# A change to a kernel

A Trainium2 kernel in raw Bass. Each change is traced through the code before it is run; then its result is given, and at the end why.

## The inputs

From the reference program:

~~~python
kernel_name = 'mk_conv_attn_hybrid_d2_conv_nhwc256_r2_813df9'
~~~

The reference program's inputs, by name, type and shape:

~~~text
x: float32 [2, 32, 32, 128]
L0_conv_qkv_w: float32 [128, 384]
L0_conv_qkv_b: float32 [384]
L0_conv_rpb: float32 [8, 13, 13]
L0_conv_proj_w: float32 [128, 128]
L0_conv_proj_b: float32 [128]
L0_conv_g1_w: float32 [128, 32]
L0_conv_g1_b: float32 [32]
L0_conv_g2_w: float32 [32, 1]
L0_conv_g2_b: float32 [1]
L0_conv_ln_g: float32 [128]
L0_conv_ln_b: float32 [128]
L1_attn_Wt: float32 [128, 32]
L1_attn_Wx: float32 [128, 32]
L1_attn_bh: float32 [32]
L1_attn_Wa: float32 [32, 1]
L1_attn_ba: float32 [1]
L1_ffn_gate_w: float32 [128, 8]
L1_ffn_gate_b: float32 [8]
L1_ffn_w1: float32 [8, 128, 512]
L1_ffn_b1: float32 [8, 512]
L1_ffn_w2: float32 [8, 512, 128]
L1_ffn_b2: float32 [8, 128]
~~~

## The kernel

This version passes the check below. Parts that the changes do not touch are left out, as marked.

~~~python
from contextlib import ExitStack
import numpy as np
import concourse.bass as bass
from concourse import mybir
F32 = mybir.dt.float32
I32 = mybir.dt.int32
U32 = mybir.dt.uint32
ALU = mybir.AluOpType
ACT = mybir.ActivationFunctionType
AX = mybir.AxisListType.X
P = 128
B, HT, WD, C = 2, 32, 32, 128
NT = B * HT * WD
L = HT * WD
ROWS = P // WD
NB = NT // P
BPI = NB // B
KW_ = 7
HALO = KW_ // 2
NH, HD = 8, 16
HP = 32
NG = 4
TOP, INNER, BOTTOM = range(3)
KEY_ROWS = (ROWS + 4, ROWS + 2 * HALO, ROWS + 4)
KEYS = tuple(rows * WD for rows in KEY_ROWS)
KMAX = KEYS[INNER]
CHUNKS = tuple(-(-k // P) for k in KEYS)
PW = CHUNKS[INNER] * P
# ... lines 29 to 35 stand in the diff
GH = C // 4
QPG = P // U
CH = 8
NE, FF = 8, 512
FC = FF // P
# ... lines 41 to 45 left out
HL = L // 2
BPH = BPI // 2
T = NB * CH
BIG = 1e30
FLT_MAX = float(np.finfo(np.float32).max)
SCALE = float(HD) ** -0.5
# ... lines 52 to 62 left out
def kind_of(j):
    return TOP if j % BPI == 0 else BOTTOM if j % BPI == BPI - 1 else INNER
# ... lines 65 to 71 left out
def chunks_before(rho):
    return sum(CHUNKS[kind_of(p // 2)] for p in range(rho))
# ... lines 74 to 81 left out
class Chain:
    def __init__(self, eng, sem):
        self.eng, self.sem, self.n = eng, sem, 0
    def __call__(self, instruction):
        self.n += 1
        instruction.then_inc(self.sem, 1)
        self.eng.wait_ge(self.sem, self.n)
    def end(self):
        self.eng.sem_clear(self.sem)
# ... lines 91 to 100 left out
def rsqrt_one(nc, link, y, half, w):
    link(nc.vector.tensor_scalar(w.bitcast(I32), half.bitcast(I32), 1, None, ALU.arith_shift_right))
    link(nc.vector.tensor_scalar(y.bitcast(I32), w.bitcast(I32), -1.0, float(0x5F3759DF - (1 << 22) - (1 << 31)), ALU.mult, ALU.add))
# ... lines 104 to 113 stand in the diff
        self.last = first + units - 1
GROUPS = []
# ... lines 116 to 122 left out
FINAL = {g.block: n for n, g in enumerate(GROUPS) if g.half != 0}
PEND = [GROUPS[FINAL[p]].last for p in range(NB)]
# ... lines 125 to 132 left out
def sums_at(t):
    img, keys_3 = T // 2, project_step(NB - 1) + 9
    gate = lambda u: -10 if u < 4 * BPH else KEYS_1 if u < img else KEYS_2 if u < img + 4 * BPH else keys_3
    return [u for u in range(T) if max(u - DEPTH + 1, gate(u)) == t]
def leasts_before(n):
    return n if GROUPS[n].half is None or (n and GROUPS[n - 1].half is None) else n - 1
# ... lines 139 to 154 stand in the diff
    return next((rho for rho in range(RS, NR) if step(rho) == t), None)
def block_at(t, step):
    return next((j for j in range(BS, NB) if step(j) == t), None)
def turn_at(t):
    return next(((rho, c) for rho in range(RS, NR) for c in range(CHUNKS[kind_of(rho // 2)])
                 if turn_step(rho, c) == t), None)
def query_block(t, phase):
    return next((p for p in range(NB) if PEND[p] + 1 + phase == t), None)
def group_end(t):
    return next((n for n, g in enumerate(GROUPS) if g.last + 1 == t), None)
# ... lines 165 to 180 stand in the diff
            return ctx.enter_context(nc.sbuf_tensor(name, shape, dt))
        def sem(name):
            return ctx.enter_context(nc.semaphore(name))
        cst = sb("cst", [P, CST_COLS])
        def c_(name, lo=0, hi=None):
            a, b = CST[name]
            return cst[:, a + lo:(a + hi if hi is not None else b)]
        xT = sb("xT", [P, NT])
        x_one = sb("x_one", [P, NB, C + 1])
        x_all = x_one[:, :, 0:C]
# ... lines 191 to 208 left out
        o += TILES * C
        high, low, fill, good = (front[:, o + i * 3 * C:o + (i + 1) * 3 * C].rearrange("p (n c) -> p n c", n=3)
# ... lines 211 to 224 stand in the diff
        w1 = back[:, 0:NE * FF].rearrange("p (e f) -> p e f", e=NE)
        w2 = back[:, NE * FF:2 * NE * FF].rearrange("p (e c d) -> p e c d", e=NE, c=FC)
        o = 2 * NE * FF
        b2w = back[:, o:o + TILES * C].rearrange("p (n c) -> p n c", n=TILES)
        o += TILES * C
# ... lines 230 to 236 stand in the diff
        gt = sb("gt", [P, NB])
        k4 = sb("k4", [P, NT])
        q4 = sb("q4", [P, B * L // QPG])
# ... lines 240 to 242 left out
        nmh = sb("nmh", [P, BPH])
        nml = sb("nml", [P, 1])
        nmin = sb("nmin", [P, 1])
# ... lines 246 to 271 left out
        ps = ctx.enter_context(nc.psum_tensor("ps", [P, 8 * 512], F32))
        def bank(i, lo=0, hi=512):
# ... lines 274 to 280 stand in the diff
        gz_done, gt_ready = sem("gz_done"), sem("gt_ready")
        s_done, n_ready, p_ready, pt_done = sem("s_done"), sem("n_ready"), sem("p_ready"), sem("pt_done")
        ptd_ready, pta_ready, pv_done = sem("ptd_ready"), sem("pta_ready"), sem("pv_done")
        ots_ready, z_done, rz_ready, zt_done = sem("ots_ready"), sem("z_done"), sem("rz_ready"), sem("zt_done")
        otn_ready, proj_done, y_ready = sem("otn_ready"), sem("proj_done"), sem("y_ready")
        pair_done = sem("pair_done")
        turn_done, turn_copied = sem("turn_done"), sem("turn_copied")
        sixth_done, sixth_read = sem("sixth_done"), sem("sixth_read")
        misc_done, misc_read, scratch_read = sem("misc_done"), sem("misc_read"), sem("scratch_read")
        ln_scale, ln_rows, ln_last = sem("ln_scale"), sem("ln_rows"), sem("ln_last")
        t_ready = [sem(f"t_ready{i}") for i in range(4)]
        tT_done, tT_ready = sem("tT_done"), sem("tT_ready")
        k4_done, k4_ready, q4_done, q4_ready = sem("k4_done"), sem("k4_ready"), sem("q4_done"), sem("q4_ready")
        pool_sums, dve_sums, h_ready, h_used = sem("pool_sums"), sem("dve_sums"), sem("h_ready"), sem("h_used")
        least_ready, pm_ready = sem("least_ready"), sem("pm_ready")
        xn_ready, oh_ready, slot_ready = sem("xn_ready"), sem("oh_ready"), sem("slot_ready")
        blank_ready, blank_st, ld_b2 = sem("blank_ready"), sem("blank_st"), sem("ld_b2")
        t2_st = [sem(f"t2_st{i}") for i in range(2)]
        scattered = [sem(f"scattered{i}") for i in range(2)]
        ld_xe, ld_xr = [sem(f"ld_xe{i}") for i in range(4)], [sem(f"ld_xr{i}") for i in range(2)]
        xeT_done, xeT_ready = sem("xeT_done"), sem("xeT_ready")
        w1_done, h_out = sem("w1_done"), sem("h_out")
        w2_done, ye_ready, y_out = sem("w2_done"), sem("ye_ready"), sem("y_out")
# ... lines 304 to 312 stand in the diff
        def act_turned(rho, c):
            return chunks_before(rho) - rho + (1 if c == 0 else 2)
        def turn_bank(rho, c):
            return 4 + (chunks_before(rho) + c) % 2
        def probs_before(rho, c):
# ... lines 318 to 324 stand in the diff
        NEW_KEYS = [0, 4 * BPH, T // 2, T // 2 + 4 * BPH]
# ... lines 326 to 339 left out
        def _(sp):
# ... lines 341 to 362 stand in the diff
                    sp.dma_start(b2w, b2_d.rearrange("p (n c) -> p n c", n=TILES)).then_inc(ld_b2, 16)
                store(i)
            sp.wait_ge(h_used, T)
            for i in range(2):
                sp.wait_ge(scattered[i], 16 * NB // 2)
            def fetch(to, lo, hi, c0, c1, done):
                src = xbuf_d[lo * P:hi * P, c0:c1].rearrange("(n p) c -> p n c", p=P)
                sp.dma_start(to[:, lo:hi, :], src).then_inc(done, 16)
# ... lines 371 to 376 left out
            sp.wait_ge(out_st, 16 * TILES)
            for i in range(2):
                sp.wait_ge(t2_st[i], 16 * NB // 2)
        @block.gpsimd
        def _(pool):
# ... lines 382 to 418 left out
            def key_query_sums(u):
                g = GROUPS[GROUP_AT[u]]
                img, half = g.block // BPI, g.half
                if u >= DEPTH:
                    pool.wait_ge(h_used, u - DEPTH + 1)
                if u in NEW_KEYS:
                    pool.wait_ge(k4_ready, 1 + NEW_KEYS.index(u))
                    pool.wait_ge(q4_ready, 1 + NEW_KEYS.index(u))
# ... lines 427 to 433 left out
            def scatter(i):
# ... lines 435 to 437 left out
                nc.gpsimd.indirect_dma_start(xbuf_d, bass.IndirectOffsetOnAxis(ap=slots[i % 2][:, :], axis=0),
# ... lines 439 to 454 stand in the diff
                if t == middle + 5:
# ... lines 456 to 489 left out
        def _(pe):
# ... lines 491 to 530 left out
            def score_pair(rho, pair):
                pe.wait_ge(n_ready, NG * rho + 2 * pair)
# ... lines 533 to 535 left out
            def turn_probs(rho, c):
                j, r = divmod(rho, 2)
                if c == 0:
                    pe.wait_ge(p_ready, NG * (rho + 1))
                if c >= 2:
                    pe.wait_ge(pta_ready, act_turned(rho, 0))
                elif rho:
                    past = CHUNKS[kind_of((rho - 1) // 2)] - 2 + c
                    if past == 1:
                        pe.wait_ge(ptd_ready, rho)
                    else:
# ... lines 547 to 553 stand in the diff
                    pe.wait_ge(p_ready, NG * (rho + 1))
# ... lines 555 to 561 stand in the diff
                j, r = divmod(rho, 2)
                chunks = CHUNKS[kind_of(j)]
                for c in range(chunks):
                    for g in range(NG):
# ... lines 566 to 569 left out
            def values(rho):
                pe.wait_ge(ptd_ready, rho + 1)
                pe.wait_ge(pta_ready, act_turned(rho, 0 if CHUNKS[kind_of(rho // 2)] == 2 else 2))
# ... lines 573 to 589 left out
            def sums(j):
                pe.wait_ge(ots_ready, j + 1)
                if j:
                    pe.wait_ge(y_ready, j)
# ... lines 594 to 597 left out
            def misc_free(t):
                if misc_uses(t):
                    pe.wait_ge(misc_read, misc_uses(t))
                if scales_before(t):
                    pe.wait_ge(scratch_read, scales_before(t))
            def sums_late(t, j):
                pe.wait_ge(sixth_read, sixth_reads(values_step(2 * j + 1)) + 1)
                if j == BS:
                    pe.wait_ge(y_ready, BS)
                else:
                    misc_free(t)
                head_sums(j).then_inc(misc_done, 1)
            def spread_sums(j):
                for r in range(2):
                    last = nc.tensor.transpose(bank(7, (r + 1) * P, (r + 2) * P),
                                               rzx[j % 2][:, r * P:(r + 1) * P], c_("ident"))
# ... lines 614 to 617 left out
            def spread_late(t, j):
                pe.wait_ge(rz_ready, j + 1)
                misc_free(t)
                spread_sums(j).then_inc(misc_done, 1)
# ... lines 622 to 628 left out
                project_heads(j).then_inc(proj_done, 1)
# ... lines 630 to 635 stand in the diff
            pe.wait_ge(q_ready, 4)
# ... lines 637 to 647 left out
            for rho in range(RS):
# ... lines 649 to 653 left out
                    values(rho - 1)
# ... lines 655 to 685 stand in the diff
                if half == 0:
                    pe.wait_ge(h_ready, t + 1)
                    if t == 0:
                        pe.wait_ge(q4_ready, 1)
# ... lines 690 to 692 left out
                for at, _, keys, _, row, c in (tiles if keys_whole(t) else tiles[half * QPG:(half + 1) * QPG]):
                    to, at = (half, at + half * HL) if keys_whole(t) else (g.block % 2, at)
# ... lines 695 to 718 left out
                nc.tensor.transpose(bank(7, 3 * P, 4 * P), rec[p % 2][:, 0:C], c_("ident")).then_inc(misc_done, 1)
            def logits(t, p):
                misc_free(t)
                nc.tensor.matmul(bank(7, NH, NH + NE), xnT[:, :], c_("gate"), start=True, stop=True).then_inc(misc_done, 1)
            def counts(t, p):
# ... lines 724 to 727 left out
                nc.tensor.matmul(at, ones[:, :], osum[:, :], start=False, stop=True).then_inc(misc_done, 1)
            def keep_clock(n):
                for _ in range(n):
                    nc.tensor.matmul(bank(3, 0, P), c_("ident"), c_("tri"), start=True, stop=True)
            for t in range(begin(RS), END):
                rho = round_at(t, begin)
                if rho is not None:
                    if rho == RPI:
                        pe.wait_ge(q_ready, 8)
                        pe.wait_ge(k_ready, 4)
                    if rho == RPI + 2:
                        pe.wait_ge(q4_ready, 2)
                    if rho == NR - 1:
                        pe.wait_ge(tT_ready, 3)
                    score_pair(rho, 0)
                rho = round_at(t - 1, begin)
                if rho is not None:
                    score_pair(rho, 1)
                if t == begin(RS):
# ... lines 747 to 757 stand in the diff
                if t == ENTRY:
                    pe.wait_ge(n_ready, NG * RPI)
# ... lines 760 to 770 left out
                if t in ROWS_STEPS:
                    pe.wait_ge(turn_copied, turn_uses(t))
                    value_rows(3 + ROWS_STEPS.index(t), 4).then_inc(turn_done, 1)
# ... lines 774 to 779 left out
                j = block_at(t, project_step)
                if j is not None:
                    project_late(t, j)
                if t == KEYS_1:
                    pe.wait_ge(n_ready, NG * (RPI + 2))
                    turn_tokens(1, 2)
                    query_columns(1, 3)
                    pe.wait_ge(dve_sums, NEW_KEYS[1])
                    key_half(1, 5)
                if t == TOKENS_2:
                    pe.wait_ge(n_ready, NG * (NR - 1))
                    turn_tokens(2, 3)
                if t == KEYS_2:
                    pe.wait_ge(n_ready, NG * NR)
                    key_half(2, 2)
                    query_columns(2, 3)
                if t == late_rows + 7:
                    pe.wait_ge(q4_ready, 3)
                    turn_tokens(3, 3)
                if t == late_rows + 8:
                    query_columns(3, 3)
# ... lines 801 to 818 stand in the diff
                    energies(t, 0)
                if turn_at(t):
                    turn_probs_late(*turn_at(t))
# ... lines 822 to 828 stand in the diff
            def turn_slots(q):
# ... lines 830 to 846 left out
            def second_product(e):
                pe.wait_ge(h_out, FC * (e + 1))
                for k, row, at, n in parts_of(e):
                    to = slot_bank(k)
# ... lines 851 to 868 left out
        def _(act):
            act.wait_ge(small_ready, 1)
            def query_rows(img, i, r, frm):
                act.wait_ge(q_done, 4 * img + 2 * i + r + 1)
                nc.scalar.activation(q_par[r][:, i * 512:(i + 1) * 512], bank(frm), ACT.Identity,
                                     bias=sbq[:, r:r + 1], scale=SCALE).then_inc(q_ready, 1)
            def soften(rho, gs):
                j, r = divmod(rho, 2)
# ... lines 877 to 883 stand in the diff
                if c == 0 and rho >= 2:
# ... lines 885 to 891 left out
            def tokens_out(half, frm):
                act.wait_ge(tT_done, half + 1)
                nc.scalar.activation(xT[:, half * 512:(half + 1) * 512], bank(frm), ACT.Copy).then_inc(tT_ready, 1)
            def keys_out(half, frm):
                act.wait_ge(k4_done, half + 1)
                nc.scalar.activation(k4[:, half * 512:(half + 1) * 512], bank(frm), ACT.Copy).then_inc(k4_ready, 1)
# ... lines 898 to 903 left out
            nc.scalar.activation(g1, bank(7), ACT.Relu, bias=c_("bg1")).then_inc(g1_ready, 1)
            for rho in range(RS):
                if rho >= 2 and rho % 2 == 0:
                    heads_out((rho - 2) // 2)
                if rho == 0:
                    act.wait_ge(gz_done, 1)
                    nc.scalar.activation(gt[:, :].rearrange("p (g k) -> p k g", g=NG),
                                         bank(7, 0, NB).rearrange("p (k g) -> p k g", g=NG), ACT.Tanh,
                                         bias=hg2b[:, :], scale=0.5).then_inc(gt_ready, 1)
# ... lines 913 to 923 stand in the diff
                nc.scalar.activation(ring[t % DEPTH], ring[t % DEPTH], ACT.Tanh).then_inc(h_ready, 1)
            def soften_main(p):
                act.wait_ge(least_ready, FINAL[p] + 1)
                lo = 0
                if GROUPS[FINAL[p]].half is not None:
                    lo = HL
                    nc.scalar.activation(pm[:, 0:HL], pmh[:, p % BPI, :], ACT.Exp, bias=nmin[:, :], scale=-1.0)
                nc.scalar.activation(pm[:, lo:L], pm[:, lo:L], ACT.Exp, bias=nmin[:, :], scale=-1.0).then_inc(pm_ready, 1)
# ... lines 932 to 952 stand in the diff
                    n, at = (3 - i) * P, (5 * q + 3 * i) * P
                    nc.scalar.activation(xeT[:, at:at + n], bank(4 + i, 0, n), ACT.Copy).then_inc(xeT_ready, 1)
            def rectified(e):
                if e >= 2:
                    act.wait_ge(w2_done, (e - 2) // 2 * 5 + (2 if e % 2 == 0 else 5))
                for c in range(FC):
                    act.wait_ge(w1_done, FC * e + c + 1)
                    nc.scalar.activation(h[e % 2][:, c, :], bank(c, 0, CAP), ACT.Relu,
                                         bias=c_("b1", e * FC + c, e * FC + c + 1)).then_inc(h_out, 1)
            def gate_exps(half):
                act.wait_ge(ld_xr[half], 16)
                nc.scalar.activation(lge[:, half * 10:(half + 1) * 10, :], xr[:, half * 10:(half + 1) * 10, C:C + NE],
                                     ACT.Exp).then_inc(ge_ready, 1)
# ... lines 966 to 976 left out
        def _(dve):
# ... lines 978 to 982 left out
            def key_rows(i, frm):
                dve.wait_ge(k_done, i + 1)
                at = i % 2 * 512
                nc.vector.tensor_scalar(kT[:, at:at + 512], bank(frm), c_("bk"), None, ALU.add).then_inc(k_ready, 1)
# ... lines 987 to 991 left out
            def value_rows(group, frm):
                img, n = divmod(4 * group, VB)
                return nc.vector.tensor_tensor(vals[:, n:n + 4, :, 0:HD],
                                               bank(frm).rearrange("p (n h d) -> p n h d", n=4, h=NH),
                                               c_("bv").rearrange("p (h d) -> p h d", h=NH)[:, None, :, :].broadcast_to(
                                                   [P, 4, NH, HD]), ALU.add).then_inc(v_ready, 1)
            def bias_score(rho, g, frm):
# ... lines 999 to 1012 stand in the diff
                    bias_score(rho, g, g)
            def bias_pair(rho, pair):
                dve.wait_ge(pair_done, 2 * (rho - RS) + pair + 1)
                for g in range(2 * pair, 2 * pair + 2):
                    bias_score(rho, g, 2 + g % 2)
            def turned(rho):
                dve.wait_ge(pt_done, chunks_before(rho) + 2)
# ... lines 1020 to 1022 left out
            def turned_late(rho, c):
                dve.wait_ge(turn_done, probs_before(rho, c) + 1)
                if rho < RS + 2:
                    dve.wait_ge(pv_done, rho - 1)
                else:
                    dve.wait_ge(sixth_done, sixth_writes(values_step(rho - 2)) + 1)
# ... lines 1029 to 1063 left out
            def gated_late(t, j):
                dve.wait_ge(misc_done, misc_uses(t + 1))
                gate_heads(j).then_inc(misc_read, 1)
            def heads_out_late(t, j):
                dve.wait_ge(sixth_done, sixth_writes(t + 1))
                nc.vector.tensor_copy(ots[j % 2][:, :], bank(6, 0, 2 * P)).then_inc(sixth_read, 1)
# ... lines 1070 to 1077 left out
            def scale(lo, hi, half, w):
                a = slice(lo, hi)
                link(nc.vector.tensor_scalar(half, mvs[:, a, 1], 1e-5, 0.5, ALU.add, ALU.mult))
                rsqrt_start(nc, link, lny[:, a], half, w)
# ... lines 1082 to 1088 stand in the diff
                for j in range(lo, hi):
                    last = nc.vector.tensor_scalar(to[:, j, :], y_all[:, j, :], mvs[:, j, 0:1], lny[:, j:j + 1],
# ... lines 1091 to 1093 left out
            def weigh_rows(lo, hi):
                rows = y_all[:, lo:hi, :]
                link(nc.vector.tensor_tensor(rows, rows, c_("lng")[:, None, :].broadcast_to([P, hi - lo, C]), ALU.mult))
                link(nc.vector.tensor_tensor(rows, rows, c_("lnb")[:, None, :].broadcast_to([P, hi - lo, C]), ALU.add))
                link.end()
            key_rows(0, 2)
# ... lines 1100 to 1106 stand in the diff
            dve.wait_ge(v_done, 3)
            value_rows(2, 6)
            nc.vector.memset(ones[:, :], 1.0)
            for rho in range(RS):
# ... lines 1111 to 1117 stand in the diff
                    link(nc.vector.tensor_scalar(gate[:, :], gt[:, :], 0.5, 0.5, ALU.mult, ALU.add))
                    dve.wait_ge(ld_rest, 16)
                    link(nc.vector.tensor_scalar(osum[:, :], c_("limit"), 0.5 + CAP, 1.0 / P, ALU.subtract, ALU.mult))
# ... lines 1121 to 1129 left out
                if rho == 8:
                    dve.wait_ge(y_ready, 3)
                    row_stats(0, 3)
                if rho == 9:
                    dve.wait_ge(y_ready, 4)
# ... lines 1135 to 1145 left out
            def key_query_sums(u):
                g = GROUPS[GROUP_AT[u]]
                img, half = g.block // BPI, g.half
                if u >= DEPTH:
                    dve.wait_ge(h_used, u - DEPTH + 1)
                if u in NEW_KEYS:
                    dve.wait_ge(k4_ready, 1 + NEW_KEYS.index(u))
                    dve.wait_ge(q4_ready, 1 + NEW_KEYS.index(u))
                base = 5 * 512 if img == 0 else 2 * 512
                if half is None and img == 0:
                    base -= HL
                if half == 1 and img == 0:
                    base -= HL
# ... lines 1159 to 1164 left out
            def least(n):
# ... lines 1166 to 1168 left out
                if g.half == 0:
# ... lines 1170 to 1172 left out
                    nc.vector.tensor_tensor_reduce(out=pmh[:, k, :], in0=bank(p % 2), in1=c_("ba").broadcast_to([P, HL]),
                                                   scale=-1.0, scalar=3e38, op0=ALU.add, op1=ALU.min,
                                                   accum_out=nmh[:, k:k + 1]).then_inc(least_ready, 1)
                    return
                if p:
                    dve.wait_ge(turn_done, main_before(p - 1, 1) + 1)
                if g.half == 1:
# ... lines 1180 to 1186 stand in the diff
                nc.vector.tensor_tensor_reduce(out=pm[:, :], in0=ps[:, 0:L], in1=c_("ba").broadcast_to([P, L]),
                                               scale=-1.0, scalar=3e38, op0=ALU.add, op1=ALU.min,
                                               accum_out=nmin[:, :]).then_inc(least_ready, 1)
# ... lines 1190 to 1196 stand in the diff
                r = rec[p % 2]
                dve.wait_ge(sixth_done, sixth_writes(t + 1))
# ... lines 1199 to 1206 left out
                dve.sem_inc(sixth_read, 1)
# ... lines 1208 to 1233 left out
            def slotted(t, p):
                cum, oha, past = (bank(7, at, at + NE) for at in (NH + NE, 72, 80))
# ... lines 1236 to 1245 left out
                dve.sem_inc(misc_read, 1)
                link.end()
            def tokens_out(half, frm):
                dve.wait_ge(tT_done, half + 1)
                nc.vector.tensor_copy(xT[:, half * 512:(half + 1) * 512], bank(frm)).then_inc(tT_ready, 1)
            def keys_out(half, frm):
                dve.wait_ge(k4_done, half + 1)
                nc.vector.tensor_copy(k4[:, half * 512:(half + 1) * 512], bank(frm)).then_inc(k4_ready, 1)
            for t in range(begin(RS), END):
# ... lines 1255 to 1261 stand in the diff
                    tokens_out(1, 2)
                    dve.wait_ge(q4_done, 2)
                    nc.vector.tensor_scalar(q4[:, P:2 * P], bank(3, 0, P), c_("bh"), None, ALU.add).then_inc(q4_ready, 1)
                    keys_out(1, 5)
                if t == TOKENS_2:
                    tokens_out(2, 3)
                if t == KEYS_2:
                    keys_out(2, 2)
                    dve.wait_ge(q4_done, 3)
                    nc.vector.tensor_scalar(q4[:, 2 * P:3 * P], bank(3, 0, P), c_("bh"), None, ALU.add).then_inc(q4_ready, 1)
                if t == late_rows + 7:
                    tokens_out(3, 3)
                if t == late_rows + 8:
                    dve.wait_ge(q4_done, 4)
                    nc.vector.tensor_scalar(q4[:, 3 * P:4 * P], bank(3, 0, P), c_("bh"), None, ALU.add).then_inc(q4_ready, 1)
                if t == late_rows + 9:
                    keys_out(3, 3)
                if group_end(t) is not None:
                    least(group_end(t))
                for u in sums_at(t):
# ... lines 1282 to 1289 stand in the diff
                    bias_pair(rho, 1)
                if t == begin(RS):
                    inverse(BS - 1)
                if t == begin(RS) + 1:
# ... lines 1294 to 1305 left out
                if t in ROWS_STEPS:
                    dve.wait_ge(turn_done, turn_uses(t) + 1)
                    dve.wait_ge(sixth_done, sixth_writes(values_step(RPI - 1) + 1))
                    value_rows(3 + ROWS_STEPS.index(t), 4)
                    dve.wait_ge(v_ready, 4 + ROWS_STEPS.index(t))
# ... lines 1311 to 1319 left out
                    scaled_late(t, j)
# ... lines 1321 to 1348 stand in the diff
                    dve.sem_inc(ln_last, 1)
                    link.end()
                if t == project_step(7) + 1:
                    dve.wait_ge(misc_read, misc_uses(t))
# ... lines 1353 to 1356 left out
                if t == project_step(7) + 2:
# ... lines 1358 to 1362 left out
                    dve.sem_inc(t_ready[1], 1)
# ... lines 1364 to 1425 left out
def _layouts(i):
# ... lines 1427 to 1444 left out
    parts = {
# ... lines 1446 to 1453 left out
        "bh": col(np.tile(a["L1_attn_bh"], QPG)), "ba": rows(a["L1_attn_ba"]),
# ... lines 1455 to 1461 left out
    for j in (0, 1, BPI - 1):
        kind, r0 = kind_of(j), ROWS * j
        k0 = first_key(j) // WD
        table = np.full((ROWS, WD, NH, KEY_ROWS[kind], WD), -BIG, f)
# ... lines 1466 to 1492 left out
~~~

## The check

Each version is built for the chip and then run in the instruction-level simulator with its race detector on. The run must end, and the outputs must be finite and agree with the reference within bounds. A version can fail by a data race, a semaphore race, a deadlock, NaN or inf, wrong values, a read of memory that it has not written, or a refusal by the build. The simulator fills memory that was never written with NaN and refuses most reads of bytes that still belong to an earlier tile.

## Change 1, to the kernel above

~~~diff
--- before.py
+++ after.py
@@ -29,7 +29,7 @@
 VB = 12
 NR = 2 * NB
 RPI = NR // B
-RS = 12
+RS = 14
 BS = RS // 2
 U = 32
 DEPTH = 4
@@ -104,10 +104,11 @@
     for _ in range(3):
         link(nc.vector.tensor_scalar(w, y, y, half, ALU.mult, ALU.mult))
         link(nc.vector.tensor_scalar(y, w, 1.5, y, ALU.subtract, ALU.mult))
-BEGIN = dict(zip(range(RS, NR), [-6, -3, 0, 3] + [8 + 4 * k for k in range(8)] + [39 + 3 * k for k in range(8)]))
-ROWS_STEPS = (8, 9, 10)
-ENTRY = 5
-KEYS_1, TOKENS_2, KEYS_2 = 14, 59, 62
+BEGIN = dict(zip(range(RS, NR), [-5, -3] + [4 + 4 * k for k in range(8)] + [36 + 3 * k for k in range(8)]))
+ROWS_STEPS = (4, 5, 6)
+ENTRY = 1
+NORM_1 = 0
+KEYS_1, TOKENS_2, KEYS_2 = 10, 56, 59
 class Group:
     def __init__(self, block, half, first, units):
         self.block, self.half, self.first, self.units = block, half, first, units
@@ -139,16 +140,16 @@
 def begin(rho):
     return BEGIN[rho]
 def turn_step(rho, c):
-    return begin(rho) + 3 + c
+    return begin(rho) + 4 + c
 def values_step(rho):
-    return begin(rho) + 3 + CHUNKS[kind_of(rho // 2)]
+    return begin(rho) + 4 + CHUNKS[kind_of(rho // 2)]
 def sums_step(j):
     return values_step(2 * j + 1) + 1
 def spread_step(j):
     return values_step(2 * j + 1) + 2
 def project_step(j):
     t = values_step(2 * j + 1) + 3
-    while t - 7 in PEND:
+    while t - 8 in PEND:
         t += 1
     return t
 def round_at(t, step):
@@ -165,16 +166,16 @@
 def turn_uses(t):
     n = sum(r < t for r in ROWS_STEPS)
     n += sum(turn_step(rho, c) < t for rho in range(RS, NR) for c in range(CHUNKS[kind_of(rho // 2)]))
-    return n + sum(PEND[p] + 2 + half < t for p in range(NB) for half in range(2))
+    return n + sum(PEND[p] + 3 + half < t for p in range(NB) for half in range(2))
 def sixth_writes(t):
     n = sum(values_step(rho) < t for rho in range(RS, NR))
-    return n + sum(PEND[p] + 5 < t for p in range(NB))
+    return n + sum(PEND[p] + 6 < t for p in range(NB))
 def sixth_reads(t):
     n = sum(values_step(2 * j + 1) < t for j in range(BS, NB))
-    return n + sum(PEND[p] + 5 < t for p in range(NB))
+    return n + sum(PEND[p] + 6 < t for p in range(NB))
 def misc_uses(t):
     n = sum((sums_step(j) < t) + (spread_step(j) < t) + (project_step(j) < t) for j in range(BS, NB))
-    return n + sum(PEND[p] + 1 + k < t for p in range(NB) for k in (6, 7, 8))
+    return n + sum(PEND[p] + 1 + k < t for p in range(NB) for k in (7, 8, 9))
 def program(nc, cst_d, xT_d, x_d, top_d, inner_d, bottom_d, w1_d, w2_d, b2_d, xbuf_d, out_d):
     with ExitStack() as ctx:
         def sb(name, shape, dt=F32):
@@ -211,14 +212,15 @@
                                  for i in range(4))
         good = good.bitcast(U32)
         assert o + 12 * C <= DEPTH * QPG * L
-        back = sb("back", [P, NH * sum(KEYS) + 4 * NG * PW])
+        back = sb("back", [P, NH * (KEYS[TOP] + KEYS[INNER]) + 5 * NG * PW])
         o, btab = 0, []
-        for k in KEYS:
+        for k in KEYS[:2]:
             btab.append(back[:, o:o + NH * k].rearrange("p (h k) -> p h k", h=NH))
             o += NH * k
+        btab.append(btab[TOP])
         prob = [back[:, o + i * NG * PW:o + (i + 1) * NG * PW].rearrange("p (g k) -> p g k", g=NG)
-                for i in range(2)]
-        o += 2 * NG * PW
+                for i in range(3)]
+        o += 3 * NG * PW
         pts = [back[:, o + i * NG * PW:o + (i + 1) * NG * PW].rearrange("p (c k) -> p c k", c=PW // P)
                for i in range(2)]
         size = o + 2 * NG * PW
@@ -230,7 +232,7 @@
         assert o <= size
         ots = [sb(f"ots{i}", [P, 2 * P]) for i in range(2)]
         otn = [sb(f"otn{i}", [P, 2 * P]) for i in range(2)]
-        mn = [sb(f"mn{i}", [P, NG]) for i in range(2)]
+        mn = [sb(f"mn{i}", [P, NG]) for i in range(3)]
         rzx = [sb(f"rzx{i}", [P, NH * HP]) for i in range(2)]
         sbq = sb("sbq", [P, 2])
         hg2b = sb("hg2b", [P, 1])
@@ -274,7 +276,7 @@
             return ps[:, 512 * i + lo:512 * i + hi]
         ld_cst, ld_rest, ld_x, ld_w = sem("ld_cst"), sem("ld_rest"), sem("ld_x"), sem("ld_w")
         ld_xT = [sem(f"ld_xT{i}") for i in range(4)]
-        ld_tab = [sem(f"ld_tab{i}") for i in range(3)]
+        ld_edge, ld_inner = sem("ld_edge"), sem("ld_inner")
         small_ready, pads_ready = sem("small_ready"), sem("pads_ready")
         q_done, k_done, v_done, g1_done = sem("q_done"), sem("k_done"), sem("v_done"), sem("g1_done")
         q_ready, k_ready, v_ready, g1_ready = sem("q_ready"), sem("k_ready"), sem("v_ready"), sem("g1_ready")
@@ -304,9 +306,9 @@
         ge_ready, prb_ready, b2w_ready, dest_ready = sem("ge_ready"), sem("prb_ready"), sem("b2w_ready"), sem("dest_ready")
         out_st = sem("out_st")
         dve_chain, pool_chain = sem("dve_chain"), sem("pool_chain")
-        END = T + 12
+        END = T + 13
         middle, late_rows = project_step(11), project_step(NB - 1)
-        SCALES = (project_step(6) + 1, project_step(6) + 3, project_step(7) + 1, project_step(7) + 2,
+        SCALES = (NORM_1, NORM_1 + 3, project_step(7) + 1, project_step(7) + 2,
                   middle + 2, middle + 8, late_rows + 1, late_rows + 4)
         def scales_before(t):
             return sum(a < t for a in SCALES)
@@ -318,7 +320,7 @@
             t = turn_step(rho, c)
             return turn_uses(t) + (t in ROWS_STEPS)
         def main_before(p, half):
-            t = PEND[p] + 2 + half
+            t = PEND[p] + 3 + half
             return turn_uses(t) + (t in ROWS_STEPS) + (1 if turn_at(t) else 0)
         def keys_whole(u):
             return GROUPS[GROUP_AT[u]].half is None
@@ -341,22 +343,24 @@
             sp.dma_start(cst[:, 0:CST_FIRST], cst_d[:, 0:CST_FIRST]).then_inc(ld_cst, 16)
             for i in range(2):
                 sp.dma_start(xT[:, i * 512:(i + 1) * 512], xT_d[:, i * 512:(i + 1) * 512]).then_inc(ld_xT[i], 16)
-            sp.dma_start(btab[TOP].rearrange("p h k -> p (h k)"), top_d).then_inc(ld_tab[TOP], 16)
+            sp.dma_start(btab[TOP].rearrange("p h k -> p (h k)"), top_d).then_inc(ld_edge, 16)
             for i in range(2, 4):
                 sp.dma_start(xT[:, i * 512:(i + 1) * 512], xT_d[:, i * 512:(i + 1) * 512]).then_inc(ld_xT[i], 16)
-            sp.dma_start(btab[INNER].rearrange("p h k -> p (h k)"), inner_d).then_inc(ld_tab[INNER], 16)
+            sp.dma_start(btab[INNER].rearrange("p h k -> p (h k)"), inner_d).then_inc(ld_inner, 16)
             sp.dma_start(cst[:, CST_FIRST:CST_COLS], cst_d[:, CST_FIRST:CST_COLS]).then_inc(ld_rest, 16)
             sp.dma_start(x_all[:, :, :], x_d.rearrange("(n p) c -> p n c", p=P)).then_inc(ld_x, 16)
-            sp.dma_start(btab[BOTTOM].rearrange("p h k -> p (h k)"), bottom_d).then_inc(ld_tab[BOTTOM], 16)
             sp.wait_ge(blank_ready, 1)
             sp.dma_start(xbuf_d.rearrange("(n p) c -> p n c", p=P),
                          rec[0][:, None, :].broadcast_to([P, TILES, REC])).then_inc(blank_st, 16)
+            for past, table in ((2, bottom_d), (RPI, top_d), (RPI + 2, bottom_d)):
+                sp.wait_ge(n_ready, NG * past)
+                sp.dma_start(btab[TOP].rearrange("p h k -> p (h k)"), table).then_inc(ld_edge, 16)
             def store(i):
-                sp.wait_ge(sixth_read, sixth_reads(PEND[i] + 6))
+                sp.wait_ge(sixth_read, sixth_reads(PEND[i] + 7))
                 sp.dma_start(out_d[i * P:(i + 1) * P, :], rec[i % 2][:, C:2 * C]).then_inc(t2_st[i % 2], 16)
             past = values_step(NR - 1)
             for i in range(NB):
-                if PEND[i] + 5 > past and (i == 0 or PEND[i - 1] + 5 <= past):
+                if PEND[i] + 6 > past and (i == 0 or PEND[i - 1] + 6 <= past):
                     sp.wait_ge(sixth_done, sixth_writes(past + 1))
                     sp.dma_start(w1, w1_d.rearrange("p (e f) -> p e f", e=NE)).then_inc(ld_w, 16)
                     sp.dma_start(w2, w2_d.rearrange("p (e c d) -> p e c d", e=NE, c=FC)).then_inc(ld_w, 16)
@@ -439,16 +443,16 @@
                                              rec[i % 2][:, :], None, bounds_check=NE * CAP - 1,
                                              oob_is_err=False).then_inc(scattered[i % 2], 16)
             for t in range(begin(RS), END):
-                p = query_block(t, 10)
+                p = query_block(t, 11)
                 if p is not None:
                     scatter(p)
                 for u in sums_at(t):
                     key_query_sums(u)
-                if t == project_step(6) + 2:
+                if t == NORM_1 + 1:
                     scale_rows(2, 4, 7)
                     weigh_rows("lng", ALU.mult, 4, 7)
                     weigh_rows("lnb", ALU.add, 4, 7, done=True)
-                if t == project_step(6) + 4:
+                if t == NORM_1 + 4:
                     normal_rows(2, 4, 7)
                 if t == middle + 4:
                     scale_rows(3, 8, 12)
@@ -547,7 +551,7 @@
                         pe.wait_ge(pta_ready, act_turned(rho - 1, past))
                 for g in range(NG):
                     last = nc.tensor.transpose(bank(turn_bank(rho, c), g * P, (g + 1) * P),
-                                               prob[r][:, g, c * P:(c + 1) * P], c_("ident"))
+                                               prob[rho % 3][:, g, c * P:(c + 1) * P], c_("ident"))
                 last.then_inc(pt_done, 1)
             def turn_probs_late(rho, c):
                 if c == 0:
@@ -555,7 +559,7 @@
                 if probs_before(rho, c):
                     pe.wait_ge(turn_copied, probs_before(rho, c))
                 for g in range(NG):
-                    last = nc.tensor.transpose(bank(4, g * P, (g + 1) * P), prob[rho % 2][:, g, c * P:(c + 1) * P],
+                    last = nc.tensor.transpose(bank(4, g * P, (g + 1) * P), prob[rho % 3][:, g, c * P:(c + 1) * P],
                                                c_("ident"))
                 last.then_inc(turn_done, 1)
             def value_products(rho):
@@ -630,6 +634,22 @@
             def project_late(t, j):
                 misc_free(t)
                 project_heads(j).then_inc(misc_done, 1)
+            def turn_tokens(half, to):
+                pe.wait_ge(t_ready[half], 2 if half == 1 else 1)
+                for k in range(4):
+                    last = nc.tensor.transpose(bank(to, k * P, (k + 1) * P), x_all[:, 4 * half + k, :], c_("ident"))
+                last.then_inc(tT_done, 1)
+            def key_half(half, to):
+                pe.wait_ge(tT_ready, half + 1)
+                nc.tensor.matmul(bank(to), c_("wx4"), xT[:, half * 512:(half + 1) * 512],
+                                 start=True, stop=True).then_inc(k4_done, 1)
+            def query_columns(half, to):
+                pe.wait_ge(tT_ready, half + 1)
+                by4 = xT[:, half * HL:(half + 1) * HL].rearrange("p (m g) -> p g m", g=QPG)
+                for g in range(QPG):
+                    last = nc.tensor.matmul(bank(to, 0, P)[g * U:(g + 1) * U, :], c_("wt"), by4[:, g, :],
+                                            start=True, stop=True)
+                last.then_inc(q4_done, 1)
             project_in(0, (0, 1, 2))
             project_in(1, (3, 4, 5))
             value_rows(0, 6).then_inc(v_done, 1)
@@ -655,31 +675,19 @@
                 turn_probs(rho, 0)
                 if rho >= 2 and rho % 2 == 0:
                     sums((rho - 2) // 2)
+                if rho == RS - 1:
+                    pe.wait_ge(n_ready, NG * RS)
+                    turn_tokens(0, 0)
                 turn_probs(rho, 1)
                 if rho >= 2 and rho % 2 == 0:
                     spread((rho - 2) // 2)
                 if CHUNKS[kind_of(rho // 2)] > 2:
                     turn_probs(rho, 2)
-            def turn_tokens(half, to):
-                pe.wait_ge(t_ready[half], 2 if half == 1 else 1)
-                for k in range(4):
-                    last = nc.tensor.transpose(bank(to, k * P, (k + 1) * P), x_all[:, 4 * half + k, :], c_("ident"))
-                last.then_inc(tT_done, 1)
-            def key_half(half, to):
-                pe.wait_ge(tT_ready, half + 1)
-                nc.tensor.matmul(bank(to), c_("wx4"), xT[:, half * 512:(half + 1) * 512],
-                                 start=True, stop=True).then_inc(k4_done, 1)
-            def query_columns(half, to):
-                pe.wait_ge(tT_ready, half + 1)
-                by4 = xT[:, half * HL:(half + 1) * HL].rearrange("p (m g) -> p g m", g=QPG)
-                for g in range(QPG):
-                    last = nc.tensor.matmul(bank(to, 0, P)[g * U:(g + 1) * U, :], c_("wt"), by4[:, g, :],
-                                            start=True, stop=True)
-                last.then_inc(q4_done, 1)
-            pe.wait_ge(n_ready, NG * RS)
             values(RS - 1)
+            query_columns(0, 1)
             pe.wait_ge(ptd_ready, RS)
             pe.wait_ge(pta_ready, chunks_before(RS) - RS)
+            key_half(0, 5)
             def energies(t, half):
                 n = GROUP_AT[t]
                 g = GROUPS[n]
@@ -747,11 +755,8 @@
                     sums(BS - 1)
                 if t == begin(RS) + 1:
                     spread(BS - 1)
-                    turn_tokens(0, 0)
                 if t == begin(RS) + 2:
                     project(BS - 1)
-                    key_half(0, 5)
-                    query_columns(0, 1)
                 rho = round_at(t, values_step)
                 if rho is not None:
                     values_late(t, rho)
@@ -801,18 +806,18 @@
                 if t == late_rows + 9:
                     pe.wait_ge(q4_ready, 4)
                     key_half(3, 3)
-                p = query_block(t, 4)
+                p = query_block(t, 5)
                 if p is not None:
                     attend(t, p)
                     if p == NB - 1:
                         keep_clock(10)
-                p = query_block(t, 6)
+                p = query_block(t, 7)
                 if p is not None:
                     turn_normed(t, p)
-                p = query_block(t, 7)
+                p = query_block(t, 8)
                 if p is not None:
                     logits(t, p)
-                p = query_block(t, 8)
+                p = query_block(t, 9)
                 if p is not None:
                     counts(t, p)
                 if 0 <= t < T:
@@ -822,7 +827,7 @@
                 if 0 <= t < T:
                     energies(t, 1)
                 for half in range(2):
-                    p = query_block(t, 1 + half)
+                    p = query_block(t, 2 + half)
                     if p is not None:
                         turn_main(p, half)
             keep_clock(28)
@@ -877,7 +882,8 @@
                 n = KEYS[kind_of(j)]
                 for g in gs:
                     act.wait_ge(n_ready, NG * rho + g + 1)
-                    nc.scalar.activation(prob[r][:, g, 0:n], prob[r][:, g, 0:n], ACT.Exp, bias=mn[r][:, g:g + 1],
+                    p = prob[rho % 3][:, g, 0:n]
+                    nc.scalar.activation(p, p, ACT.Exp, bias=mn[rho % 3][:, g:g + 1],
                                          scale=-1.0).then_inc(p_ready, 1)
             def turned(rho, c):
                 act.wait_ge(pt_done, chunks_before(rho) + c + 1)
@@ -913,11 +919,16 @@
                 if rho + 1 < RS:
                     soften(rho + 1, (0, 1))
                 turned(rho, 0)
+                if rho == RS - 1:
+                    tokens_out(0, 0)
                 if rho + 1 < RS:
                     soften(rho + 1, (2, 3))
                 if CHUNKS[kind_of(rho // 2)] > 2:
                     turned(rho, 2)
             heads_out(BS - 1)
+            act.wait_ge(q4_done, 1)
+            nc.scalar.activation(q4[:, 0:P], bank(1, 0, P), ACT.Identity, bias=c_("bh")).then_inc(q4_ready, 1)
+            keys_out(0, 5)
             def hidden_units(t):
                 act.wait_ge(pool_sums, t + 1)
                 act.wait_ge(dve_sums, t + 1)
@@ -932,21 +943,15 @@
             for t in range(begin(RS), END):
                 if 0 <= t < T:
                     hidden_units(t)
-                p = query_block(t, 1)
+                p = query_block(t, 2)
                 if p is not None:
                     soften_main(p)
-                rho = round_at(t - 1, begin)
+                rho = round_at(t - 2, begin)
                 if rho is not None:
                     soften(rho, (0, 1))
-                rho = round_at(t - 2, begin)
+                rho = round_at(t - 3, begin)
                 if rho is not None:
                     soften(rho, (2, 3))
-                if t == begin(RS) + 1:
-                    tokens_out(0, 0)
-                if t == begin(RS) + 2:
-                    keys_out(0, 5)
-                    act.wait_ge(q4_done, 1)
-                    nc.scalar.activation(q4[:, 0:P], bank(1, 0, P), ACT.Identity, bias=c_("bh")).then_inc(q4_ready, 1)
             def turned_slots(q):
                 for i in range(2):
                     act.wait_ge(xeT_done, 2 * q + i + 1)
@@ -999,14 +1004,14 @@
                 j, r = divmod(rho, 2)
                 kind = kind_of(j)
                 n = KEYS[kind]
-                if g == 0 and 2 <= rho < RS + 2:
-                    dve.wait_ge(pt_done, chunks_before(rho - 1))
-                if g == 0 and rho >= RS + 2:
-                    dve.wait_ge(turn_done, probs_before(rho - 2, CHUNKS[kind_of((rho - 2) // 2)] - 1) + 1)
-                nc.vector.tensor_tensor_reduce(out=prob[r][:, g, 0:n], in0=bank(frm, 0, n),
+                if g == 0 and 3 <= rho < RS + 3:
+                    dve.wait_ge(pt_done, chunks_before(rho - 2))
+                if g == 0 and rho >= RS + 3:
+                    dve.wait_ge(turn_done, probs_before(rho - 3, CHUNKS[kind_of((rho - 3) // 2)] - 1) + 1)
+                nc.vector.tensor_tensor_reduce(out=prob[rho % 3][:, g, 0:n], in0=bank(frm, 0, n),
                                                in1=btab[kind][:, 2 * g + r, :], scale=-1.0, scalar=3e38,
                                                op0=ALU.add, op1=ALU.min,
-                                               accum_out=mn[r][:, g:g + 1]).then_inc(n_ready, 1)
+                                               accum_out=mn[rho % 3][:, g:g + 1]).then_inc(n_ready, 1)
             def bias_scores(rho):
                 dve.wait_ge(s_done, rho + 1)
                 for g in range(NG):
@@ -1082,7 +1087,8 @@
                 for _ in range(2):
                     rsqrt_turn(nc, link, lny[:, a], half, w)
             def scale_late(t, lo, hi):
-                dve.wait_ge(misc_done, misc_uses(t + 1))
+                if misc_uses(t + 1):
+                    dve.wait_ge(misc_done, misc_uses(t + 1))
                 scale(lo, hi, bank(7, 32, 32 + hi - lo), bank(7, 48, 48 + hi - lo))
                 dve.sem_inc(scratch_read, 1)
             def normal_rows(to, lo, hi):
@@ -1100,7 +1106,7 @@
             key_rows(1, 5)
             dve.wait_ge(v_done, 1)
             value_rows(0, 6)
-            dve.wait_ge(ld_tab[TOP], 16)
+            dve.wait_ge(ld_edge, 16)
             bias_scores(0)
             dve.wait_ge(v_done, 2)
             value_rows(1, 7)
@@ -1111,7 +1117,7 @@
                 j = (rho - 2) // 2
                 if rho + 1 < RS:
                     if rho == 1:
-                        dve.wait_ge(ld_tab[INNER], 16)
+                        dve.wait_ge(ld_inner, 16)
                     bias_scores(rho + 1)
                 if rho == 2:
                     dve.wait_ge(gt_ready, 1)
@@ -1180,7 +1186,7 @@
                     link(nc.vector.tensor_tensor_reduce(out=pm[:, HL:L], in0=bank(p % 2), in1=c_("ba").broadcast_to([P, HL]),
                                                         scale=-1.0, scalar=3e38, op0=ALU.add, op1=ALU.min,
                                                         accum_out=nml[:, :]))
-                    nc.vector.tensor_tensor(nmin[:, :], nml[:, :], nmh[:, p % BPI:p % BPI + 1],
+                    nc.vector.tensor_scalar(nmin[:, :], nml[:, :], nmh[:, p % BPI:p % BPI + 1], None,
                                             ALU.min).then_inc(least_ready, 1)
                     link.end()
                     return
@@ -1190,7 +1196,7 @@
             def turned_main(p, half):
                 dve.wait_ge(turn_done, main_before(p, half) + 1)
                 if p and half == 0:
-                    dve.wait_ge(sixth_done, sixth_writes(PEND[p - 1] + 6))
+                    dve.wait_ge(sixth_done, sixth_writes(PEND[p - 1] + 7))
                 nc.vector.tensor_copy(ptm[:, 4 * half:4 * half + 4, :].rearrange("p k q -> p (k q)"),
                                       bank(4)).then_inc(turn_copied, 1)
             def attended(t, p):
@@ -1255,7 +1261,7 @@
                 if turn_at(t - 1):
                     turned_late(*turn_at(t - 1))
                 for half in range(2):
-                    p = query_block(t - 1, 1 + half)
+                    p = query_block(t - 1, 2 + half)
                     if p is not None:
                         turned_main(p, half)
                 if t == KEYS_1:
@@ -1282,8 +1288,8 @@
                     key_query_sums(u)
                 rho = round_at(t, begin)
                 if rho is not None:
-                    if rho == RPI - 2:
-                        dve.wait_ge(ld_tab[BOTTOM], 16)
+                    if rho in (RPI - 2, RPI, NR - 2):
+                        dve.wait_ge(ld_edge, 16 * (2 + (RPI - 2, RPI, NR - 2).index(rho)))
                     bias_pair(rho, 0)
                 rho = round_at(t - 1, begin)
                 if rho is not None:
@@ -1321,28 +1327,28 @@
                 j = block_at(t, project_step)
                 if j is not None:
                     gated_late(t, j)
-                p = query_block(t, 4)
+                p = query_block(t, 5)
                 if p is not None:
                     attended(t, p)
-                p = query_block(t, 5)
+                p = query_block(t, 6)
                 if p is not None:
                     normed(p)
-                p = query_block(t, 6)
+                p = query_block(t, 7)
                 if p is not None:
                     turned_normed(t)
-                p = query_block(t, 7)
+                p = query_block(t, 8)
                 if p is not None:
                     route(t, p)
-                p = query_block(t, 8)
+                p = query_block(t, 9)
                 if p is not None:
                     slotted(t, p)
-                if t == project_step(6) + 1:
-                    dve.wait_ge(misc_read, misc_uses(t))
+                if t == NORM_1:
+                    dve.wait_ge(y_ready, BS)
                     row_stats(4, 7)
                     scale_late(t, 4, 7)
                     dve.sem_inc(ln_scale, 1)
                     link.end()
-                if t == project_step(6) + 3:
+                if t == NORM_1 + 3:
                     dve.wait_ge(ln_rows, 2)
                     row_stats(4, 7)
                     scale_late(t, 4, 7)
~~~

### Trace

1. The diff in order.
 - `RS` 12→14, so `BS` is 7.
 - New `BEGIN`, `ROWS_STEPS` (4,5,6), `ENTRY` 1, `NORM_1` 0, `KEYS_1` 14→10, `TOKENS_2` 56, `KEYS_2` 59.
 - `turn_step` and `values_step` move one step later, and the query-block phases move by one (`turn_uses`, `sixth_*`, `misc_uses`, `END`, store, scatter).
 - `back` holds two tables and five prob/pts slabs; `btab[BOTTOM]` aliases `btab[TOP]`. `prob` and `mn` become three deep.
 - `ld_tab` becomes `ld_edge` and `ld_inner`, with three reloads on SP gated by `n_ready`.
 - `SCALES` uses `NORM_1`. PE moves `turn_tokens(0,0)`, `query_columns(0,1)` and `key_half(0,5)` into the prologue (banks 0, 1, 5).
 - ACT moves the matching copies, and its soften phases shift by one.
 - DVE: `bias_score` waits, a conditional `misc_done` wait, `nmin` by `tensor_scalar`, `ld_edge` waits, and `NORM_1` steps.

2. Space and layout. `KEYS` is (256, 320, 256) and `PW` is 384. Old `back`: 8·832+4·1536 = 12800 columns; new: 8·576+5·1536 = 12288. `size` is 4608+3·1536+2·1536 = 12288, so tables, three probs and two pts fit exactly. w1 and w2 take 8192 columns, plus `b2w`; `assert o <= size` guards the total. Space shrinks apart from two small `mn` columns, so it closes. The pad columns 320..383 of `prob[2]` are read by chunk 2 of round 2; the pad fill lies in lines left out, so that point stays open.

3. Shared edge table: can a reload overwrite a table still being read? Block 0 uses rounds 0 and 1; SP waits `n_ready` ≥ 8, which those eight reductions produce. Bottom arrives as `ld_edge` 32, awaited at round 14. Top is fetched after `n_ready` ≥ 64 (rounds 0..15) and awaited as 48 at round 16. Bottom again follows 72 and is awaited as 64 at round 30. Each DMA is issued only after DVE has passed the wait on the previous one, so completion counts cannot mix, which is the partial-count hazard of the Trainium skill's page "DMA: Bandwidth & Descriptors". This closes.

4. Three-deep prob. Round `rho` overwrites round `rho-3`. For 3 ≤ rho < 17 the wait is `pt_done >= chunks_before(rho - 2)`, meaning all turns through round rho-3; at rho 16 it is `chunks_before(14)`, every prologue turn. From 17 on, `turn_done` reaches the last chunk of rho-3; round 14's last turn is at −5+4+1 = 0, and round 17 begins at 8. `mn` is read by ACT before `p_ready`, which precedes those turns. Producer, soften and both turn functions all index `% 3`. Closed.

5. Prologue key work. At rho 13 PE waits `n_ready` ≥ 56 before writing bank 0, so the bias reads of banks 0..3 are over. ACT copies bank 0 out after `tT_done`. `query_columns(0,1)` waits `tT_ready` ≥ 1. `key_half(0,5)` follows `ptd_ready` ≥ 14 and the `pta_ready` total, so banks 4 and 5 are drained. ACT's `q4` and key copies follow `q4_done` and `k4_done`, and PE waits `q4_ready` at t = 0 before the energies. No cycle appears here.

6. `NORM_1` = 0. `values_step(15)` = −3+4+2 = 3, so the first misc use is at 4, and `misc_uses(1)` counts 0; the new `if` skips a zero wait. `y_ready` ≥ 7 belongs to block 6, projected at t = −3. `project_step(7)` is 6, so `t_ready[1]` gets DVE's part at t = 8. The `nmin` change passes a [P,1] SBUF scalar beside one SBUF input, legal on VectorE.

7. `KEYS_1` = 10. Question: are all waits at that step met by then? PE at t = 10 waits `n_ready` ≥ 4·18 = 72; round 17 begins at 8 and DVE finishes its second pair at 9. It runs `turn_tokens(1, 2)` and `query_columns(1, 3)`, which DVE serves. Next comes `pe.wait_ge(dve_sums, NEW_KEYS[1])`, then `key_half(1, 5)`. With `NB` = 16, `BPI` = 8 and `BPH` = 4, `NEW_KEYS` is [0, 16, 64, 80], so PE needs 16 sums.

8. When does DVE give them? `sums_at` places unit u at `max(u - DEPTH + 1, gate(u))` with `DEPTH` 4 and gate −10 for u < 16. Thus u = 0 is at max(−3,−10) = −3, u = 8 at 5, u = 12 at 9, u = 13 at 10, u = 14 at 11, u = 15 at 12. ACT waits `dve_sums, t + 1` for unit t, so the count is one per unit. After step 9 DVE has counted 13.

9. Could DVE reach the missing three first? Inside its step 10 the order is printed: the `KEYS_1` block (`tokens_out(1, 2)`, `q4_done` 2, `keys_out(1, 5)`), then `group_end`, then `for u in sums_at(t)`. `keys_out(1, 5)` does `dve.wait_ge(k4_done, 2)`. The second `k4_done` increment comes only from `key_half(1, 5)`, behind PE's wait for 16. Even u = 13 stands behind this wait on DVE, and 14 and 15 are in later steps. VectorE's queue is strict FIFO according to the Trainium skill's PSUM page, so nothing passes. PE waits for DVE and DVE for PE.

10. The old number checks the reading: with `KEYS_1` = 14, unit 15's sums came at t = 12, two steps before, so 16 was reached. The wait protects bank 5, which image 0's early sums read at `base = 5 * 512`, so its threshold is intended. `KEYS_2` = 59 uses other banks and is never reached.

11. Weighing. The edge reloads, triple buffer and prologue key work close in the printed lines; the pad of `prob[2]` cannot be judged. The wait cycle at step 10 holds on every schedule, being fixed by counts: 13 against 16. Forecast: the run stops with PE on `dve_sums` and DVE on `k4_done`.

Verdict before the run: it deadlocks (chance of passing: 4 in 100).

### Result

The version failed with a data race.

~~~text
PsumBankConflict: PSUM bank conflict (core 0): DVE WRITE(ps) and the earlier PE WRITE(ps) both use PSUM bank 7, partitions 0-31, and nothing orders them: the earlier instruction is PE instruction #539 and engine DVE is only synchronized with PE instructions through #523.
Prior Instruction I-1787 :  PE Matmult out=[dt.float32@ps_set+3588:[[4096, 128], [1, 4]]] in=[dt.float32@cst_set+1065:[[1759, 128], [1, 4]], dt.float32@ots1_set+128:[[256, 128], [1, 128]]] start_tensor_calc=True stop_tensor_calc=True tile_size=(128, 128) tile_position=(0, 0)  update:S[misc_done]++1
Current Instruction I-5729 : DVE TensorScalarPtr out=[dt.float32@ps_set+3616:[[4096, 128], [1, 3]]] in=[dt.float32@mvs_set+9:[[32, 128], [2, 3]], 0.00001, 0.5] op0=AluOpType.add reverse0=False op1=AluOpType.mult reverse1=False apply_transpose=False is_tensor_scalar_addr=False is_scalar_tensor_tensor=False is_tensor_tensor_scan=False negate_second_output=False  update:S[dve_chain]++1
~~~

## Trying a fix

DVE's write is at 3616 = 7·512 + 32, reading `mvs` from column 9: `scale_late(t, 4, 7)`. PE #539 writes bank 7 from column 4, reads `ots1`, raises `misc_done`: `head_sums(7)`, from `sums_late` at t = 4. `NORM_1` puts the scalings at 0 and 3, before that first use; `scales_before(4)` is 2. But the `j == BS` branch waits only for `y_ready` and skips `misc_free`, so PE runs past DVE. It needs `scratch_read` there; only the later writer can wait. Trace steps 7 to 9 hold too, hidden so far: 16 sums complete at step 12. Round 18 holds banks 2 and 3 at 12 and 13, so `KEYS_1` becomes 14, after `n_ready` 76, and the `q4_ready` wait moves to round 19, lest round 18 deadlock.

~~~diff
--- before.py
+++ after.py
@@ -109,5 +109,5 @@
 ENTRY = 1
 NORM_1 = 0
-KEYS_1, TOKENS_2, KEYS_2 = 10, 56, 59
+KEYS_1, TOKENS_2, KEYS_2 = 14, 56, 59
 class Group:
     def __init__(self, block, half, first, units):
@@ -609,6 +609,5 @@
                 if j == BS:
                     pe.wait_ge(y_ready, BS)
-                else:
-                    misc_free(t)
+                misc_free(t)
                 head_sums(j).then_inc(misc_done, 1)
             def spread_sums(j):
@@ -744,5 +743,5 @@
                         pe.wait_ge(q_ready, 8)
                         pe.wait_ge(k_ready, 4)
-                    if rho == RPI + 2:
+                    if rho == RPI + 3:
                         pe.wait_ge(q4_ready, 2)
                     if rho == NR - 1:
@@ -787,5 +786,5 @@
                     project_late(t, j)
                 if t == KEYS_1:
-                    pe.wait_ge(n_ready, NG * (RPI + 2))
+                    pe.wait_ge(n_ready, NG * (RPI + 3))
                     turn_tokens(1, 2)
                     query_columns(1, 3)
~~~

At t = 4 PE waits for two `scratch_read` counts, given at DVE steps 0 and 3, neither of which needs PE's step 4. At 14 DVE has counted 16 sums and 76 reductions, and unit 16 moves only from step 13 to 14. Round 19 begins at 16, after `q4_ready` 2. The later phases, never reached by the run, remain the risk; the printed counts favour a pass. Chance of passing: 66 in 100.

The patched version passed the check.

The patched version passed, so the race is gone and no stop followed; it was not run on a chip. `misc_free(t)` cures the race. The other three hunks take away the wait cycle that the trace counted, though no run showed that cycle and none tested a hunk alone. They give back one part of the change, `KEYS_1` 14→10, so image 0's second key half comes four steps later than the change meant.

## Why change 1 failed

The rule behind the message: two engines that access one PSUM bank in the same 32-partition quadrant (the message names partitions 0-31) need an order, whatever the columns. In the kernel before the change the scalings came at `project_step(6) + 1` and later, after the first late sums of `BS` = 6, so the skipped `misc_free` would have had no scaling to wait for.

The fault could also strike on the chip: the Trainium skill's PSUM page measures a TensorE write against a VectorE write in one bank and quadrant as an error, disjoint columns included.

The trace in hindsight. Step 6 missed the fault, though its counts hold. It found that `misc_uses(1)` counts 0 and treated the skipped wait as harmless. It looked at step 0 only, not at the second scaling at step 3, where `misc_uses(4)` is 0 as well, and never asked what keeps PE's first late sums off bank 7. No step visited `sums_late`.

Steps 7 to 9 stand on recount: 13 sums against 16, with DVE held on `k4_done` 2. No run showed that cycle, because the race stopped the failing run first, and the patched version does not have it. Step 11's ranking assumed that nothing earlier failed, so its forecast and the verdict named the wrong stop. Step 2 has a small slip that does not matter here: `mn` grows by one buffer of `NG` = 4 columns, not by two columns.

To carry over. When a change moves an engine's use of a shared PSUM bank within a schedule, check every special-case branch that skips the bank's usual wait, from both engines' sides, with the new step numbers.
